# A change to a kernel

A Trainium2 kernel in raw Bass. Each change is traced through the code before it is run; then its result is given, and at the end why.

## The inputs

From the reference program:

~~~python
kernel_name = 'mk_sandwich_d1_jaxref_r8_24f7d8'
_drawn_inputs = setup_inputs
def setup_inputs(seed: int=0):
    np.random.seed(seed)
    _w = jnp.asarray
    def _L0_attn_setup():
        import jax, jax.numpy as jnp
        import numpy as np
        DILATION_RATE = 4
        SEGMENT_SIZE = 64
        key = jax.random.key(seed)
        x = jax.random.normal(key, (4, 1024, 128), dtype=jnp.float32)
        return {'x': x}
    _L0_attn_in = _L0_attn_setup()
    def _L0_ffn_setup():
        import math
        import jax, jax.numpy as jnp
        import numpy as np
        B, T, D, H, E, K, S = (4, 512, 128, 256, 16, 2, 2)
        ROUTE_SCALE = 1.0
        def _swiglu(x, w1, w3, w2):
            return jax.nn.silu(x @ w1) * (x @ w3) @ w2
        key = jax.random.key(seed)
        ks = jax.random.split(key, 9)
        s = 0.02
        return {'x': jax.random.normal(ks[0], (B, T, D), jnp.float32), 'gate_w': jax.random.normal(ks[1], (D, E), jnp.float32) * s, 'gate_b': jnp.zeros((E,), jnp.float32), 'ew1': jax.random.normal(ks[2], (E, D, H), jnp.float32) * s, 'ew3': jax.random.normal(ks[3], (E, D, H), jnp.float32) * s, 'ew2': jax.random.normal(ks[4], (E, H, D), jnp.float32) * s, 'sw1': jax.random.normal(ks[5], (S, D, H), jnp.float32) * s, 'sw3': jax.random.normal(ks[6], (S, D, H), jnp.float32) * s, 'sw2': jax.random.normal(ks[7], (S, H, D), jnp.float32) * s}
    _L0_ffn_in = _L0_ffn_setup()
    _d = {'L0_attn_x': _L0_attn_in['x'], 'L0_ffn_gate_w': _L0_ffn_in['gate_w'], 'L0_ffn_gate_b': _L0_ffn_in['gate_b'], 'L0_ffn_ew1': _L0_ffn_in['ew1'], 'L0_ffn_ew3': _L0_ffn_in['ew3'], 'L0_ffn_ew2': _L0_ffn_in['ew2'], 'L0_ffn_sw1': _L0_ffn_in['sw1'], 'L0_ffn_sw3': _L0_ffn_in['sw3'], 'L0_ffn_sw2': _L0_ffn_in['sw2']}
    _x0 = _d['L0_attn_x']
    _d['L0_attn_x'] = jax.random.normal(jax.random.fold_in(jax.random.key(seed), 1), (4, 512, 128), dtype=_x0.dtype)
    del _x0
    return _d
def setup_inputs(seed=0):
    import zlib
    import numpy as np
    out = dict(_drawn_inputs(seed))
    spreads = {'L0_ffn_gate_b': (0.0, 0.1)}
    factors = {}
    for name, (base, spread) in spreads.items():
        noise = np.random.default_rng([zlib.crc32(name.encode()), seed]).standard_normal(out[name].shape)
        drawn = base * np.exp(spread * noise) if base else spread * noise
        out[name] = jnp.asarray(drawn.astype(out[name].dtype))
    for name, factor in factors.items():
        out[name] = (out[name] * factor).astype(out[name].dtype)
    return out
~~~

## The kernel

This version passes the check below. Parts that the changes do not touch are left out, as marked.

~~~python
from contextlib import ExitStack
import concourse.bass as bass
import numpy as np
from concourse import mybir
B, T, D, E, H, S = 4, 512, 128, 16, 256, 2
N = B * T
NT = N // 128
CAP = 320
CH = 8
CW = N // CH
HB = H // 128
SLOT_ROWS = (128, 128, 64)
HW = 132
# ... lines 14 to 16 left out
SHIFT = tuple(32 - sum(BITS[:k + 1]) for k in range(len(BITS)))
PAIRS = 2 * NT
HALF_UPS = 32
EARLY_UPS = 4
BEFORE_SEARCH = 14
PER_DIGIT = 2
SU = S * HB
IN_SEARCH = BEFORE_SEARCH + PER_DIGIT * (len(BITS) - 1)
ZEROED = 64
AHEAD = 4
LISTS_AHEAD = 3
SCALED = (1, 2)
UNROLLED = 8
BY_SCALAR = 2
START = 4
C_ID, C_BLOCK, C_BEFORE, C_DELTA = 0, 128, 256, 384
C_IOTA = 512
C_EIX = C_IOTA + 384
# ... lines 35 to 41 stand in the diff
C_ALL = C_PAD + HW
def constants():
    c = np.zeros((128, C_ALL), np.float32)
    p = np.arange(128)
    c[:, C_ID:C_ID + 128] = np.eye(128)
    same = p[:, None] // CH == p[None, :] // CH
    c[:, C_BLOCK:C_BLOCK + 128] = same
    c[:, C_BEFORE:C_BEFORE + 128] = same & (p[:, None] < p[None, :])
    c[:, C_DELTA:C_DELTA + 128] = np.eye(128) - np.eye(128, k=1)
    c[:, C_IOTA:C_IOTA + 384] = np.arange(384)
    c[:, C_EIX:C_EIX + E] = np.arange(E)
    c[:, C_PLACE] = p // CH + 1
# ... lines 54 to 59 stand in the diff
    c[:, C_PAD + D] = -1.0
    return c
def build(nc, x, gate_w, gate_b, ew1, ew3, ew2, sw1, sw3, sw2, consts, out):
    f32, bf16, f16, i32 = mybir.dt.float32, mybir.dt.bfloat16, mybir.dt.float16, mybir.dt.int32
    ALU, ACT, AX = mybir.AluOpType, mybir.ActivationFunctionType, mybir.AxisListType.X
    v, s_, g_ = nc.vector, nc.scalar, nc.gpsimd
    ctx = ExitStack()
    with ctx:
        def sb(name, shape, dt=f32):
            return ctx.enter_context(nc.sbuf_tensor(name, shape, dt))
        def sem(name):
            return ctx.enter_context(nc.semaphore(name))
        htab = nc.dram_tensor("htab", [N + 1, HW], f32).ap()
        ytab = nc.dram_tensor("ytab", [2 * N, D], f32).ap()
# ... lines 74 to 79 left out
        cst = sb("cst", [128, C_ALL])
        xs_in = sb("x_in", [128, NT, D])
        xn = sb("xn", [128, NT, D + 2])
        y = sb("y", [128, 2 * NT, D])
        xnT, P = y[:, 0:NT, :], y[:, NT:2 * NT, :]
        x1 = sb("x1", [128, NT, D])
        h = sb("h", [128, NT, HW])
        hT = sb("hT", [128, NT * 128])
        ones = sb("ones", [128, 2])
        zeros = sb("zeros", [128, 512])
# ... lines 90 to 109 left out
        flip = sb("flip", [128, PAIRS], i32)
        code = sb("code", [128, PAIRS], i32)
        digit_i = sb("digit_i", [128, len(BITS), PAIRS], i32)
# ... lines 113 to 125 left out
        upper_i = sb("upper_i", [128, 1], i32)
        upper = sb("upper", [128, 1], i32)
        sign_i = sb("sign_i", [128, 1], i32)
        unflip = sb("unflip", [128, 1], i32)
        lower_i = sb("lower_i", [128, 1], i32)
        limit = sb("limit", [128, 1], i32)
# ... lines 132 to 136 left out
        beforef = cst[:, C_BEFORE:C_BEFORE + 128]
        deltah = sb("deltah", [128, 128], f16)
        ident = cst[:, C_ID:C_ID + 128]
# ... lines 140 to 145 left out
        elist = sb("elist", [128, E])
        e320 = sb("e320", [128, E + AHEAD])
        elist_i = sb("elist_i", [128, E + 1], i32)
        K = sb("K", [128, CW])
        junk = sb("junk", [128, 3, CW])
        above = sb("above", [128, CW])
        tot = sb("tot", [128, 2])
        ties = sb("ties", [128, CW])
        aboves = sb("aboves", [128, CW])
        tied = sb("tied", [128, CW])
# ... lines 156 to 159 left out
        R = sb("R", [128, CW + 1], f16)
        Dl = sb("Dl", [128, CW + 1], f16)
        w1s = sb("w1s", [128, S, H])
        w3s = sb("w3s", [128, S, H])
        w2s = sb("w2s", [128, S * HB, D])
        w2m = sb("w2m", [128, S * HB, D])
        upc = sb("upc", [128, 4 * SU, 512])
        gu = sb("gu", [128, 4 * SU, 512])
# ... lines 168 to 186 stand in the diff
        P_BANK, BASE_BANK = (4, 4, 7), 7
        G_BANK, U_BANK = (1, 2), (3, 5)
        UP_BANK = [3, 5, 6, 7, 0, 1, 2, 4] + [(3, 5, 0, 1)[u % 4] for u in range(HALF_UPS - 8)]
        GATE_PARTS, GATE_BANK = ((0, 3), (3, 4)), (2, 4)
        SUM_BANK = (4, 0, 7, 1)
        def group(b, last=False):
            return slice(8 * (b % 2) + b // 2, 8 * (b % 2) + 8, 2) if last else slice(4 * b, 4 * b + 4)
        def group_tiles(b, last=False):
            return range(NT)[group(b, last)]
        def attended_pair(t):
            return bank[4 + (t // 2) % 4][:, 0:2 * (D + 2)].rearrange("p (t d) -> p t d", t=2)
        def attended(t):
            return attended_pair(t)[:, t % 2, :]
        def of_slot(ap, j):
            return ap[:, bass.ds(j, 1)]
        def load_x(eng, r2):
            for half_ in range(2):
                a = CH // 2 * half_
                for rp in range(2):
                    eng.dma_start(tiles(xs_in)[r2][rp][:, a:a + CH // 2], tiled(x)[r2][rp][:, a:a + CH // 2]).then_inc(s_x[half_], 16)
        s_id, s_const, s_w, s_bias = sem("identity_loaded"), sem("constants_loaded"), sem("weights_loaded"), sem("bias_loaded")
        s_x = [sem("x_first_half_loaded"), sem("x_second_half_loaded")]
        s_zero, s_pad, s_hw = sem("zeros_set"), sem("pad_row_written"), sem("htab_written")
# ... lines 210 to 227 left out
        s_bcc, s_tok0, s_tkf = sem("digit_copied"), sem("first_tokens_of_slots"), sem("slot_positions")
        s_xg, s_kv, s_K = sem("gathered_rows_cleared"), sem("chosen_logits_ready"), sem("expert_major_copied")
        s_up, s_sil, s_gu, s_w2m = sem("shared_up_done"), sem("shared_silu_done"), sem("shared_gu_done"), sem("mean_w2_ready")
        s_eq, s_eqt, s_R, s_D, s_Dc = (sem("ties_counted"), sem("tie_totals"), sem("rows_ready"), sem("differences_ready"),
                                       sem("differences_copied"))
        s_ge, s_G, s_tok = sem("slots_compared"), sem("prefix_rows_ready"), sem("tokens_of_slots")
        s_wl = [sem(f"expert_weights{k}_loaded") for k in range(AHEAD)]
# ... lines 235 to 240 stand in the diff
        s_y1 = sem("expert_first_tile_copied")
        s_yl = [sem("y_of_even_tiles_loaded"), sem("y_of_odd_tiles_loaded")]
        s_y3 = sem("last_choices_added")
        s_sum = sem("result_summed")
        s_n4, s_fin, s_out = sem("result_normed"), sem("result_ready"), sem("out_written")
        s_v, s_dv = sem("vector_step"), sem("vector_end_step")
        counts_from_start = (s_gt, s_dst, s_yc, s_y1, s_gtc, s_eg, s_ed, s_tok, s_tok0, s_tkf, s_G)
        def places(eng, n, body, start=0):
            def from_(i, k):
                with eng.If(i + k < n):
                    body(i + k, k % AHEAD)
                    if k + 1 < UNROLLED:
# ... lines 253 to 262 stand in the diff
                eng.dma_start(tiles(y)[r2][rp], tiled(ytab[:, :])[r2][rp]).then_inc(s_yl[rp], 16)
        def store(eng, g, r2):
            eng.wait_ge(s_fin, g + 1) if g < B - 1 else eng.wait_ge(s_fin4, 1)
            a = group(g, True).start // 2
            eng.dma_start(tiled(out)[r2][g // 2][:, a:a + 4], tiles(res)[r2][g // 2][:, a:a + 4]).then_inc(s_out, 16)
        def in_use(eng):
            return eng.value_load(elist_i[0:1, E:E + 1], min_val=2, max_val=E)
        block = ctx.enter_context(nc.Block())
        @block.sync
        def _(sp):
            load_x(sp, 0)
# ... lines 274 to 279 stand in the diff
            sp.dma_start(w3s[:], sw3.rearrange("s d h -> d s h")).then_inc(s_w, 16)
            sp.dma_start(w2s[:], sw2.rearrange("s (k p) d -> p (s k) d", p=128)).then_inc(s_w, 16)
            sp.dma_start(bias[:], gate_b.rearrange("(o e) -> o e", o=1).broadcast_to([128, E])).then_inc(s_bias, 16)
            sp.wait_ge(s_const, 16)
            sp.dma_start(htab[N:N + 1, :], cst[0:1, C_PAD:C_PAD + HW]).then_inc(s_pad, 16)
            sp.wait_ge(s_h1, 1)
            for r2 in range(2):
                for rp in range(2):
                    sp.dma_start(tiled(htab[0:N, :])[r2][rp], tiles(h)[r2][rp]).then_inc(s_hw, 16)
            sp.wait_ge(s_list, 1)
            n = in_use(sp)
            def load_weights(j, k):
                e = sp.value_load(elist_i[0:1, bass.ds(j, 1)], min_val=0, max_val=E - 1)
                sp.wait_ge(s_ed, j + 1 - AHEAD + START)
                sp.dma_start(w1e[:, k], ew1[bass.ds(e, 1)].rearrange("o d h -> d (o h)")).then_inc(s_wl[k], 16)
                sp.dma_start(w3e[:, k], ew3[bass.ds(e, 1)].rearrange("o d h -> d (o h)")).then_inc(s_wl[k], 16)
                sp.dma_start(w2e[:, k], ew2[bass.ds(e, 1)].rearrange("o (k p) d -> p (o k) d", p=128)).then_inc(s_wl[k], 16)
            places(sp, n, load_weights)
            scattered(sp, n)
            load_results(sp, 0)
            for g in range(B - 1):
                store(sp, g, 0), store(sp, g, 1)
            store(sp, B - 1, 0)
            sp.wait_ge(s_out, 128)
        @block.gpsimd
        def _(pool):
            pool.memset(half[:], -0.5).then_inc(s_half, 1)
            pool.memset(zeros[:], 0.0).then_inc(s_zero, 1)
            g_.memset(xn[:, :, D:D + 2], 1.0)
            g_.memset(P, 0.0).then_inc(s_set, 1)
            pool.wait_ge(s_half, 1)
            def normalise(k, b, shifted):
# ... lines 312 to 314 left out
                g_.tensor_tensor(rstd[k][:, q], var[k][:, q], half[:], ALU.pow).then_inc(s_r[k], 1)
                if shifted:
                    pool.wait_ge(s_r[k], seen + 1)
                    g_.tensor_tensor(shift[k][:, q], nmean[k][:, q], rstd[k][:, q], ALU.mult).then_inc(s_r[k], 1)
# ... lines 319 to 326 left out
            g_.tensor_tensor(shift[1][:], mv[1][:, :, 0], rstd[1][:], ALU.mult).then_inc(s_sh1, 1)
            pool.wait_ge(s_const, 16)
            g_.tensor_copy(levels[:], cst[:, C_IOTA + 2:C_IOTA + 66])
            for m in range(3):
                g_.tensor_scalar(rows_of[:, m], cst[0:E, C_ROWS:C_ROWS + 128], float(1 << SHIFT[m] - 16), None, ALU.mult)
            pool.wait_ge(s_id, 16)
            g_.tensor_copy(id16[:], ident[0:E, 0:E]).then_inc(s_tables, 1)
            g_.tensor_copy(deltah[:], cst[:, C_DELTA:C_DELTA + 128])
            g_.memset(onesb[:], 1.0)
            g_.memset(ones[:], 1.0).then_inc(s_set, 1)
            pool.wait_ge(s_zero, 1)
            for k in range(8):
                pool.dma_start(ytab[N // 4 * k:N // 4 * (k + 1), :].rearrange("(p r) d -> p (r d)", p=128),
                               zeros[:, :]).then_inc(s_sct[k % 2], 16)
            g_.memset(xg[:], 0.0).then_inc(s_xg, 1)
            g_.memset(h[:, :, D + 3], 0.0)
            pool.wait_ge(s_kv, 1)
            g_.tensor_copy(h[:, :, D + 1:D + 3].rearrange("p t m -> p m t"), kv[:, :].rearrange("p (m t) -> p m t", m=2))
            g_.tensor_copy(h[:, :, D], pick[:, :, 0]).then_inc(s_h1, 1)
            pool.wait_ge(s_sct[1], ZEROED)
            pool.wait_ge(s_xg, 1)
            pool.wait_ge(s_pad, 16)
# ... lines 349 to 397 stand in the diff
                normalise(3, b, True)
                q = group(b, True)
                pool.wait_ge(s_r[3], 3 * b + 2)
                g_.tensor_tensor(shift[3][:, q], shift[3][:, q], shift[1][:, q], ALU.subtract).then_inc(s_r[3], 1)
        @block.scalar
        def _(ac):
            load_x(ac, 1)
            ac.dma_start(cst[:, 0:128], consts[:, 0:128]).then_inc(s_id, 16)
            def norm(k, t, dst_, src):
                return s_.activation(dst_, src, ACT.Identity, bias=shift[k][:, t:t + 1], scale=rstd[k][:, t:t + 1])
            def norm_x(b):
                ac.wait_ge(s_r[0], 2 * b + 2)
                for t in range(4 * b, 4 * b + 4):
                    last = norm(0, t, xn[:, t, 0:D], xs_in[:, t, :])
                last.then_inc(s_xn, 1)
            def copy_xT(b):
                ac.wait_ge(s_xt, b + 1)
                s_.activation(xnT[:, 4 * b:4 * b + 4, :], bank[b % 2][:, :], ACT.Identity).then_inc(s_xtc, 1)
            def exponentials(b):
                ac.wait_ge(s_sc, b + 1)
                ac.wait_ge(s_set, 1)
                sc4 = bank[2 + b % 2][:, :].rearrange("p (t k) -> p t k", t=4)
                for r2 in range(2):
                    q = slice(64 * r2, 64 * r2 + 64)
                    s_.activation(P[q, 4 * b:4 * b + 4, q], sc4[q, :, q], ACT.Exp, scale=float(D) ** -0.5).then_inc(s_ex, 1)
            def norm_h(b):
                ac.wait_ge(s_r[2], 2 * b + 2)
                for t in range(4 * b, 4 * b + 4):
                    last = norm(2, t, h[:, t, 0:D], x1[:, t, :])
                last.then_inc(s_h, 1)
            def copy_hT(b):
                ac.wait_ge(s_ht, b + 1)
                s_.activation(hT[:, 512 * b:512 * b + 512], bank[b % 2][:, :], ACT.Identity).then_inc(s_htc, 1)
            norm_x(0), norm_x(1), copy_xT(0), copy_xT(1), exponentials(0), exponentials(1), copy_xT(2)
            copy_xT(3), exponentials(2), exponentials(3)
            def gate_exponentials(part_):
                ac.wait_ge(s_lmx, part_ + 1)
                q = slice(4 * GATE_PARTS[part_][0], 4 * GATE_PARTS[part_][1])
                s_.activation(ex[:, q, :], sc[:, q, :], ACT.Exp).then_inc(s_gex, 1)
            ac.wait_ge(s_w, 64)
            s_.activation(w2m[:], w2s[:], ACT.Identity, scale=1.0 / S).then_inc(s_w2m, 1)
            def scale_attended(b):
                ac.wait_ge(s_r[1], b + 1)
                for t in group_tiles(b):
                    ins = s_.activation(x1[:, t, :], attended(t)[:, 0:D], ACT.Identity, scale=rstd[1][:, t:t + 1])
# ... lines 443 to 448 left out
            s_.preload_act_table(ACT.Silu)
            def activate_up(u):
                at, half_ = u // 2, slice(256 * (u % 2), 256 * (u % 2) + 256)
                ac.wait_ge(s_up, u + 1)
                s_.activation(gu[:, at, half_], bank[UP_BANK[u]][:, 0:256], ACT.Silu)
                s_.activation(upc[:, at, half_], bank[UP_BANK[u]][:, 256:512], ACT.Identity).then_inc(s_sil, 1)
            for u in range(HALF_UPS):
                activate_up(u)
                if u == BEFORE_SEARCH + 4 * PER_DIGIT - 1:
                    ac.wait_ge(s_kt, 1)
                    s_.activation(K[:, :].rearrange("p (q rp r2) -> p rp r2 q", rp=2, r2=2),
                                  bank[4][:, 0:CW].rearrange("p (rp r2 q) -> p rp r2 q", rp=2, r2=2), ACT.Identity).then_inc(s_K, 1)
            n = in_use(ac)
            def copy_gathered(j, k):
                ac.wait_ge(s_gt, j + 1 + START)
                s_.activation(xgT[:, k % 2], bank[0][:, 0:CAP], ACT.Identity).then_inc(s_gtc, 1)
            def hidden(j, k):
                for hb in range(HB):
                    ac.wait_ge(s_eu, 2 * j + hb + 1)
# ... lines 468 to 478 stand in the diff
            copy_gathered(0, 0)
            def expert(j, k):
                hidden(j, k)
                with ac.If(j + 1 < n):
                    copy_gathered(j + 1, (k + 1) % AHEAD)
                weigh(j, k)
            places(ac, n, expert)
            scattered(ac, n)
            load_results(ac, 1)
            for b in range(B - 1):
                ac.wait_ge(s_r[3], 3 * b + 3)
                for i, t in enumerate(group_tiles(b, True)):
                    last = norm(3, t, total[:, t, :], bank[SUM_BANK[b]][:, 128 * i:128 * i + 128])
                last.then_inc(s_n4, 1)
            ac.wait_ge(s_r[3], 3 * B)
            for i, t in enumerate(group_tiles(B - 1, True)):
                ac.wait_ge(s_last, i + 1)
                last = s_.activation(res[:, t, :], total[:, t, :], ACT.Identity, bias=shift[3][:, t:t + 1])
            last.then_inc(s_fin4, 1)
            store(ac, B - 1, 1)
        @block.vector
        def _(dv):
            done = [0]
            def link(ins):
                done[0] += 1
                ins.then_inc(s_v, 1)
                dv.wait_ge(s_v, done[0])
            def mark(ins):
                done[0] += 1
                ins.then_inc(s_v, 1)
# ... lines 509 to 514 left out
            def stats(k, b, src):
                for i, t in enumerate(group_tiles(b, k == 3)):
# ... lines 517 to 523 left out
                if k != 1:
                    v.tensor_scalar(nmean[k][:, q], mv[k][:, q, 0], -1.0, None, ALU.mult)
                    v.tensor_scalar(var[k][:, q], mv[k][:, q, 1], EPS, None, ALU.add).then_inc(s_var[k], 1)
# ... lines 527 to 532 left out
            for b in range(BY_SCALAR, B):
                dv.wait_ge(s_r[0], BY_SCALAR + b + 1)
                for t in group_tiles(b):
                    last = v.tensor_scalar(xn[:, t, 0:D], xs_in[:, t, :], mv[0][:, t, 0:1], rstd[0][:, t:t + 1],
                                           ALU.subtract, ALU.mult)
                last.then_inc(s_xnv, 1)
            def residual_stream(b, half_):
                if b in SCALED:
                    q = slice(4 * b + 2 * half_, 4 * b + 2 * half_ + 2)
# ... lines 542 to 547 left out
            for b in range(B + 1):
                if b < B:
# ... lines 550 to 556 left out
                    counted = mark(last)
                    dv.wait_ge(s_v, copied)
# ... lines 559 to 562 left out
                if b < B:
                    dv.wait_ge(s_v, counted)
# ... lines 565 to 569 left out
                if b < B:
                    dv.wait_ge(s_v, averaged)
                    v.tensor_tensor(var[1][:, q], lsq[:, q], mv[1][:, q, 1], ALU.add).then_inc(s_var[1], 1)
# ... lines 573 to 592 left out
            def centred(part_):
                q, logits, over_experts = part_of(part_)
                dv.wait_ge(s_v, wrote["largest", part_])
                v.tensor_tensor(sc[:, q, :], logits, over_experts(mx), ALU.subtract).then_inc(s_lmx, 1)
# ... lines 597 to 601 left out
            def inverted(part_):
                q, logits, over_experts = part_of(part_)
                dv.wait_ge(s_v, wrote["summed", part_])
                wrote["inverted", part_] = mark(v.reciprocal(inv[:, q], mx[:, q]))
            def divided(part_):
                q, logits, over_experts = part_of(part_)
                dv.wait_ge(s_v, wrote["inverted", part_])
                wrote["divided", part_] = mark(v.tensor_tensor(sc[:, q, :], ex[:, q, :], over_experts(inv), ALU.mult))
            def biased(part_):
                q, logits, over_experts = part_of(part_)
                dv.wait_ge(s_v, wrote["divided", part_])
                wrote["biased", part_] = mark(v.tensor_tensor(sc[:, q, :], sc[:, q, :],
                                                              over_tiles(bias[:], len(range(NT)[q])), ALU.add))
            def best(part_):
                dv.wait_ge(s_v, wrote["biased", part_])
# ... lines 617 to 619 left out
            def picked(part_, tiles_):
                dv.wait_ge(s_v, wrote["best", part_])
# ... lines 622 to 639 left out
            v.tensor_reduce(kv[:], prod[:], AX, ALU.add).then_inc(s_kv, 1)
# ... lines 641 to 665 left out
            def find(k):
                dv.wait_ge(s_cnt, k + 1)
                v.tensor_scalar(junk_d[:, 0, 0:1 << BITS[k]], counts(k), room[:, 0:1] if k else float(CAP), None,
                                ALU.is_ge, ALU.add, accum_out=found[:, k:k + 1]).then_inc(s_found, 1)
# ... lines 670 to 677 left out
            def match(k):
                dv.wait_ge(s_bc, k + 1)
                v.tensor_scalar(digit_of[:], bank[7][:, 0:E], 1.0, None, ALU.add).then_inc(s_bcc, 1)
                dv.wait_ge(s_bcc, k + 1)
                for c in range(2):
                    q = slice(NT * c, NT * c + NT)
# ... lines 684 to 694 left out
            v.scalar_tensor_tensor(asg[:], ohp[:, 0:NT, :], -0.5, ohp[:, NT:PAIRS, :], ALU.add, ALU.add).then_inc(s_asg, 1)
            find(2), leave(2), match(2), mask(3), reach(4)
            dv.wait_ge(s_asg, 1)
            for rp in range(2):
                last = v.scalar_tensor_tensor(wmP[:, rp, :, :].rearrange("p e c -> p c e"), asg[:, rp::2, :], -2 * UNASSIGNED,
                                              lg[:, rp::2, :], ALU.mult, ALU.min)
# ... lines 701 to 703 left out
            link(v.tensor_scalar(act[:], bank[2][:, 256:256 + E], 0.5 - N / 2, None, ALU.is_gt))
            v.tensor_tensor(used[:], act[:], cst[:, C_EIX:C_EIX + E], ALU.mult)
            link(v.tensor_tensor_scan(rank[:], ones[:, 0:1].broadcast_to([128, E]), act[:], 0.0, ALU.mult, ALU.add))
            link(v.scalar_tensor_tensor(at_place[:], rank[:], cst[:, C_PLACE:C_PLACE + 1], used[:], ALU.is_equal,
                                        ALU.mult, accum_out=lval[:, 0:1]))
            v.tensor_scalar(lspread[:], cst[:, C_SPREAD:C_SPREAD + E], lval[:, 0:1], None, ALU.mult).then_inc(s_lval, 1)
# ... lines 710 to 715 left out
            v.tensor_copy(R[:, CW:CW + 1], cst[:, C_CBASE:C_CBASE + 1])
# ... lines 717 to 723 left out
            v.tensor_scalar(above[:], K[:], least, None, ALU.is_gt, ALU.add, accum_out=tot[:, 0:1])
            v.tensor_scalar(ties[:], K[:], least, None, ALU.is_equal, ALU.add, accum_out=tot[:, 1:2]).then_inc(s_eq, 1)
            dv.wait_ge(s_eq, 1)
            one = ones[:, 0:1].broadcast_to([128, CW])
            v.tensor_tensor_scan(aboves[:], one, above[:], 0.0, ALU.mult, ALU.add)
            link(v.tensor_tensor_scan(tied[:], one, ties[:], 0.0, ALU.mult, ALU.add))
            v.tensor_scalar(e320[:, 0:E], bank[2][:, 272:272 + E], float(CAP), None, ALU.mult)
            v.tensor_copy(elist[:], bank[2][:, 272:272 + E])
            v.tensor_copy(elist_i[:, 0:E], bank[2][:, 272:272 + E]).then_inc(s_list, 1)
            dv.wait_ge(s_eqt, 1)
            v.tensor_scalar(rem[:], bank[6][:, 0:1], -1.0, float(CAP), ALU.mult, ALU.add)
            link(v.tensor_copy(offs[:], bank[6][:, 2:4]))
            v.tensor_scalar(off[:], offs[:, 1:2], rem[:, 0:1], offs[:, 0:1], ALU.min, ALU.add)
            link(v.tensor_scalar(tied[:], tied[:], offs[:, 1:2], rem[:, 0:1], ALU.add, ALU.min))
            v.scalar_tensor_tensor(R[:, 0:CW], aboves[:], offs[:, 0:1], tied[:], ALU.add, ALU.add).then_inc(s_R, 1)
            link(v.tensor_tensor(gstart[:], off[:], cst[:, C_GBASE:C_GBASE + 1], ALU.add))
            dv.wait_ge(s_list, 1)
            def compare(j, k):
# ... lines 742 to 793 stand in the diff
            def end_stats(b):
                dv.wait_ge(s_sum, b + 1)
                stats(3, b, lambda i, t: bank[SUM_BANK[b]][:, 128 * i:128 * i + 128])
            def residual(b):
                q = group(b, True)
                dv.wait_ge(s_n4, b + 1)
                v.tensor_tensor(res[:, q, :], total[:, q, :], x1[:, q, :], ALU.add).then_inc(s_fin, 1)
# ... lines 801 to 803 left out
            v.tensor_tensor(y[:, q, :], y[:, q, :], y[:, NT + q.start:NT + q.stop:2, :], ALU.add).then_inc(s_y3, 1)
            end_stats(2), end_stats(3), residual(0), residual(1)
            dv.wait_ge(s_r[3], 3 * B - 2)
            for i, t in enumerate(group_tiles(B - 1, True)):
                v.scalar_tensor_tensor(total[:, t, :], bank[SUM_BANK[B - 1]][:, 128 * i:128 * i + 128],
                                       rstd[3][:, t:t + 1], x1[:, t, :], ALU.mult, ALU.add).then_inc(s_last, 1)
            residual(2)
        @block.tensor
        def _(pe):
            t_ = nc.tensor
            def keep_clock(bank_, times):
                for _i in range(times):
                    t_.matmul(bank[bank_][:], idle[:, 0:128], idle[:], start=True, stop=True)
            def transpose_x(b):
# ... lines 818 to 822 left out
                for t in range(4):
                    last = t_.transpose(bank[b % 2][:, 128 * t:128 * t + 128], xn[:, 4 * b + t, 0:D], ident)
                last.then_inc(s_xt, 1)
            def scores(b):
# ... lines 827 to 829 left out
                for t in range(4):
                    xt = xnT[:, 4 * b + t, :]
                    last = t_.matmul(bank[2 + b % 2][:, 128 * t:128 * t + 128], xt, xt, start=True, stop=True)
                last.then_inc(s_sc, 1)
            def attend(b):
# ... lines 835 to 837 left out
                for t in range(4 * b, 4 * b + 4):
                    last = t_.matmul(attended(t), P[:, t, :], xn[:, t, :], start=True, stop=True)
                last.then_inc(s_pv, 1)
            def transpose_h(b):
                pe.wait_ge(s_h, b + 1) if b < B - 1 else pe.wait_ge(s_hv, 1)
                pe.wait_ge(s_htc, b - 1) if b >= 2 else pe.wait_ge(s_xtc, b + 3)
                for t in range(4):
                    last = t_.transpose(bank[b % 2][:, 128 * t:128 * t + 128], h[:, 4 * b + t, 0:D], ident)
                last.then_inc(s_ht, 1)
            def gate(b):
                pe.wait_ge(s_htc, b + 1)
                part_ = b // 3
                for t in range(4 * b, 4 * b + 4):
                    at = E * (t - 4 * GATE_PARTS[part_][0])
                    last = t_.matmul(bank[GATE_BANK[part_]][:, at:at + E], hT[:, 128 * t:128 * t + 128], gw[:],
# ... lines 853 to 865 left out
            def up_gate(u):
                c, k, at = u // (2 * SU), u // 2 % SU, 512 * (u // (2 * SU)) + 256 * (u % 2)
# ... lines 868 to 876 left out
            def up_linear(u):
                k, at = u // 2 % SU, 512 * (u // (2 * SU)) + 256 * (u % 2)
                t_.matmul(bank[UP_BANK[u]][:, 256:512], w3s[:, k // HB, 128 * (k % HB):128 * (k % HB) + 128],
                          hT[:, at:at + 256], start=True, stop=True).then_inc(s_up, 1)
# ... lines 881 to 904 left out
            def down(t, k):
                g, i = 2 * (t % 2) + t // 8, t // 2 % 4
                t_.matmul(bank[SUM_BANK[g]][:, 128 * i:128 * i + 128],
# ... lines 908 to 929 left out
            def beside(k):
                first = BEFORE_SEARCH + PER_DIGIT * k
                up_gate(first), broadcast(k)
                if k == 4:
                    threshold(0)
                up_linear(first), ups(first + 1, first + PER_DIGIT)
# ... lines 936 to 940 left out
            for t in range(NT):
                last = t_.matmul(bank[2][:, 256:256 + E], onesb[:], asg[:, t, :], start=t == 0, stop=t == NT - 1)
# ... lines 943 to 946 left out
            for rp in range(2):
                last = t_.transpose(bank[4][:, 128 * rp:128 * rp + 128],
                                    wmP[:, rp, :, :].rearrange("p e c -> p (e c)"), ident)
# ... lines 950 to 954 left out
            t_.matmul(bank[2][:, 272:272 + E], onesb[:], lspread[:], start=True, stop=True).then_inc(s_spread, 1)
# ... lines 956 to 958 left out
            t_.matmul(bank[6][:, 0:2], cst[:, C_BLOCK:C_BLOCK + 128], tot[:], start=True, stop=True)
            t_.matmul(bank[6][:, 2:4], beforef, tot[:], start=True, stop=True).then_inc(s_eqt, 1)
# ... lines 961 to 963 left out
            t_.matmul(bank[6][:, 0:CW + 1], deltah[:], R[:], start=True, stop=True).then_inc(s_D, 1)
            pe.wait_ge(s_Dc, 1)
            def prefixes(j, k):
                pe.wait_ge(s_ge, j + 1)
# ... lines 968 to 975 stand in the diff
            ups(done_ups + 4, done_ups + 5)
            prefixes(1, 1)
            ups(done_ups + 5, done_ups + 6)
            with pe.If(n > 2):
# ... lines 980 to 990 stand in the diff
                pe.wait_ge(s_gtc, j + 1 + START)
                pe.wait_ge(s_eg, 2 * j + START)
                for hb in range(HB):
                    t_.matmul(bank[G_BANK[hb]][:, 0:CAP], w1e[:, k, 128 * hb:128 * hb + 128], xgT[:, k % 2], start=True, stop=True)
                    t_.matmul(bank[U_BANK[hb]][:, 0:CAP], w3e[:, k, 128 * hb:128 * hb + 128], xgT[:, k % 2],
                              start=True, stop=True).then_inc(s_eu, 1)
            def expert_down(j, k):
                pe.wait_ge(s_yc, j + START)
# ... lines 999 to 1006 stand in the diff
            transpose_gathered(0, 0)
            def expert(j, k):
                expert_up(j, k)
                with pe.If(j + LISTS_AHEAD < n):
                    prefixes(j + LISTS_AHEAD, k + LISTS_AHEAD)
                with pe.If(j + 1 < n):
                    transpose_gathered(j + 1, (k + 1) % AHEAD)
                expert_down(j, k)
            places(pe, n, expert)
            pe.wait_ge(s_eg, 2 * n + START)
# ... lines 1017 to 1023 left out
            for g in range(B):
# ... lines 1025 to 1029 left out
                for i, t in enumerate(group_tiles(g, True)):
                    for c in range(choices):
                        last = t_.matmul(bank[SUM_BANK[g]][:, 128 * i:128 * i + 128], ident, y[:, c * NT + t, :],
# ... lines 1033 to 1036 left out
def kernel(**inputs):
# ... lines 1038 to 1043 left out
    for name in _INS:
        a = _np.ascontiguousarray(inputs[name])
        if name == "L0_attn_x":
            a = a.reshape(N, D)
# ... lines 1048 to 1051 left out
    args.append(nc.dram_tensor("out_0", (N, D), _mybir.dt.float32, kind="ExternalOutput").ap())
    build(nc, *args)
    r = _run(nc, [arrays], core_ids=[0])
    return r.results[0]["out_0"].reshape(B, T, D)
~~~

## The check

Each version is built for the chip and then run in the instruction-level simulator with its race detector on. The run must end, and the outputs must be finite and agree with the reference within bounds. A version can fail by a data race, a semaphore race, a deadlock, NaN or inf, wrong values, a read of memory that it has not written, or a refusal by the build. The simulator fills memory that was never written with NaN and refuses most reads of bytes that still belong to an earlier tile.

## Change 1, to the kernel above

~~~diff
--- before.py
+++ after.py
@@ -35,7 +35,7 @@
 C_PLACE = C_EIX + E
 C_SPREAD = C_PLACE + 1
 C_SLOT = C_SPREAD + E
-C_GBASE = C_SLOT + 3
+C_GBASE = C_SLOT + 4
 C_CBASE = C_GBASE + 1
 C_ROWS = C_CBASE + 1
 C_PAD = C_ROWS + 128
@@ -54,6 +54,7 @@
     c[:, C_SPREAD:C_SPREAD + E] = p[:, None] == CH * np.arange(E)
     for k in range(3):
         c[:, C_SLOT + k] = p + 128 * k
+    c[:, C_SLOT + 3] = p + CAP - 128
     c[:, C_GBASE] = CAP * (p // CH)
     c[:, C_CBASE] = CW * (p % CH)
     c[:E, C_ROWS:C_ROWS + 128] = p[None, :] // CH == np.arange(E)[:, None]
@@ -168,19 +169,19 @@
         ge = sb("ge", [128, 2, 384], f16)
         tok = sb("tok", [128, 3 * (E + AHEAD + 1)], i32)
         tokf = sb("tokf", [128, 3 * (E + AHEAD + 1)])
-        idx = sb("idx", [128, AHEAD, 3], i32)
+        idx = sb("idx", [128, AHEAD * 3], i32)
         ne1 = sb("ne1", [128, AHEAD, 3])
-        dst = sb("dst", [128, AHEAD, 3], i32)
+        dst = sb("dst", [128, AHEAD * 3], i32)
         wdiff = sb("wdiff", [128, AHEAD, 3])
         wslot = sb("wslot", [128, AHEAD, 3])
-        xg = sb("xg", [128, AHEAD, 3, HW])
+        xg = sb("xg", [128, AHEAD * 3, HW])
         w1e = sb("w1e", [128, AHEAD, H])
         w3e = sb("w3e", [128, AHEAD, H])
         w2e = sb("w2e", [128, AHEAD, HB, D])
         xgT = sb("xgT", [128, 2, CAP])
         sile = sb("sile", [128, HB, CAP])
         gue = sb("gue", [128, HB, CAP])
-        ye = sb("ye", [128, 2, 3, D])
+        ye = sb("ye", [128, AHEAD * 3, D])
         total = xn[:, :, 0:D]
         res = xs_in
         bank = [ctx.enter_context(nc.psum_tensor(f"bank{i}", [128, 512], f32)) for i in range(8)]
@@ -235,6 +236,8 @@
         s_gat = [sem(f"rows{k}_gathered") for k in range(AHEAD)]
         s_sct = [sem("rows_scattered_even"), sem("rows_scattered_odd")]
         s_idx, s_dst = sem("index_copied"), sem("destinations_ready")
+        s_idx2 = sem("paired_index_copied")
+        s_lone = sem("last_third_tile_scattered")
         s_gt, s_gtc = sem("gathered_transposed"), sem("gathered_T_copied")
         s_eu, s_es, s_eg, s_ed, s_yc = (sem("expert_up_done"), sem("expert_silu_done"), sem("expert_gu_done"),
                                         sem("expert_down_done"), sem("expert_out_copied"))
@@ -253,10 +256,26 @@
                         from_(i, k + 1)
             with eng.Fori(start, E - UNROLLED + 1 + start, UNROLLED) as i:
                 from_(i, 0)
+        def columns(k):
+            first = 3 * k - k % 2
+            return slice(first, first + 3)
+        def full_columns(k):
+            return slice(3 * k, 3 * k + 2)
+        def paired_column(k):
+            return 3 * (k - k % 2) + 2
+        def place_of(m, k):
+            return 3 * k + m if m < 2 else paired_column(k)
+        def own_rows(m, k):
+            return slice(0, SLOT_ROWS[m]) if m < 2 or not k % 2 else slice(128 - SLOT_ROWS[m], 128)
+        def slots(m, k):
+            return slice(128 * m, 128 * m + 128) if m < 2 or not k % 2 else slice(CAP - 128, CAP)
+        def gathered(j, k):
+            return loaded(j, k) if not k % 2 else 32 // AHEAD * (j - k) + 32
         def loaded(j, k):
             return 48 // AHEAD * (j - k) + 48
         def scattered(eng, n):
-            eng.wait_ge(s_sct[0], 48 * ((n + 1) // 2) + ZEROED)
+            eng.wait_ge(s_lone, 16)
+            eng.wait_ge(s_sct[0], 32 * ((n + 1) // 2) + ZEROED)
             eng.wait_ge(s_sct[1], 48 * (n // 2) + ZEROED)
         def load_results(eng, r2):
             for rp in range(2):
@@ -274,6 +293,7 @@
             for s in counts_from_start:
                 sp.sem_inc(s, START)
             sp.sem_inc(s_idx, AHEAD + 1)
+            sp.sem_inc(s_idx2, AHEAD)
             sp.dma_start(cst[:, 128:C_ALL], consts[:, 128:C_ALL]).then_inc(s_const, 16)
             sp.dma_start(gw[:], gate_w).then_inc(s_w, 16)
             sp.dma_start(w1s[:], sw1.rearrange("s d h -> d s h")).then_inc(s_w, 16)
@@ -349,49 +369,80 @@
             pool.wait_ge(s_list, 1)
             n = in_use(pool)
             last_token, last_result = pool.to_reg(N), pool.to_reg(2 * N - 1)
+            def gather_rows(rows_at, place, counted):
+                g_.indirect_dma_start(
+                    out=xg[:, place, :], out_offset=None, in_=htab[:, :],
+                    in_offset=bass.IndirectOffsetOnAxis(ap=rows_at, axis=0),
+                    bounds_check=last_token, oob_is_err=False).then_inc(s_gat[counted], 16)
             def gather(j, k):
                 pool.wait_ge(s_gt, j + 1 - AHEAD + START)
                 pool.wait_ge(s_dst, j + 1 - AHEAD + START)
                 early = isinstance(j, int)
                 if early:
-                    rows_at = tok[:, 3 * j:3 * j + 3]
+                    rows_at = tok[:, 3 * j:3 * j + 2]
                 else:
                     pool.wait_ge(s_tok, j + 1 + START)
-                    rows_at = idx[:, k]
-                    g_.tensor_copy(rows_at, tok[:, bass.ds(3 * j, 3)]).then_inc(s_idx, 1)
+                    rows_at = idx[:, 3 * k:3 * k + 2]
+                    g_.tensor_copy(rows_at, tok[:, bass.ds(3 * j, 2)]).then_inc(s_idx, 1)
                 pool.wait_ge(s_hw, 64)
                 if not early:
                     pool.wait_ge(s_idx, j + 1)
-                for m, rows in enumerate(SLOT_ROWS):
-                    if early and m < 2:
+                for m in range(2):
+                    if early:
                         pool.wait_ge((s_tok0, s_tok)[m], j + 1 + START)
-                    g_.indirect_dma_start(
-                        out=xg[0:rows, k, m, :], out_offset=None, in_=htab[:, :],
-                        in_offset=bass.IndirectOffsetOnAxis(ap=rows_at[0:rows, m:m + 1], axis=0),
-                        bounds_check=last_token, oob_is_err=False).then_inc(s_gat[k], 16)
+                    gather_rows(rows_at[:, m:m + 1], 3 * k + m, k)
+            def gather_pair(j, k):
+                pool.wait_ge(s_gt, j + 2 - AHEAD + START)
+                pool.wait_ge(s_dst, j + 2 - AHEAD + START)
+                if isinstance(j, int) and j == 0:
+                    pool.wait_ge(s_tok, 2 + START)
+                else:
+                    with pool.If(j + 1 < n):
+                        pool.wait_ge(s_tok, j + 2 + START)
+                early = isinstance(j, int)
+                if early:
+                    rows_at = tok[:, 3 * j + 2:3 * j + 3]
+                else:
+                    rows_at = idx[:, 3 * k + 2:3 * k + 3]
+                    g_.tensor_copy(rows_at, tok[:, bass.ds(3 * j + 2, 1)]).then_inc(s_idx2, 2)
+                pool.wait_ge(s_hw, 64)
+                if not early:
+                    pool.wait_ge(s_idx2, j)
+                gather_rows(rows_at, 3 * k + 2, k)
+            def scatter_rows(rows, place, signal):
+                g_.indirect_dma_start(
+                    out=ytab[:, :], out_offset=bass.IndirectOffsetOnAxis(ap=dst[0:rows, place:place + 1], axis=0),
+                    in_=ye[0:rows, place, :], in_offset=None,
+                    bounds_check=last_result, oob_is_err=False).then_inc(signal, 16)
             def scatter(j, k):
                 this = pool.compute_val(j + 1 + START)
                 pool.wait_ge(s_sct[0], ZEROED)
                 pool.wait_ge(s_dst, this)
                 pool.wait_ge(s_y1, this)
-                for m, rows in enumerate(SLOT_ROWS):
-                    if m == 1:
-                        pool.wait_ge(s_sct[1], ZEROED)
-                        pool.wait_ge(s_yc, this)
-                    g_.indirect_dma_start(
-                        out=ytab[:, :], out_offset=bass.IndirectOffsetOnAxis(ap=dst[0:rows, k, m:m + 1], axis=0),
-                        in_=ye[0:rows, k % 2, m, :], in_offset=None,
-                        bounds_check=last_result, oob_is_err=False).then_inc(s_sct[k % 2], 16)
-            gather(0, 0), gather(1, 1)
-            for k in range(2, AHEAD):
-                with pool.If(n > k):
-                    gather(k, k)
+                scatter_rows(128, place_of(0, k), s_sct[k % 2])
+                pool.wait_ge(s_sct[1], ZEROED)
+                pool.wait_ge(s_yc, this)
+                scatter_rows(128, place_of(1, k), s_sct[k % 2])
+                if k % 2:
+                    scatter_rows(128, paired_column(k), s_sct[1])
+                    with pool.If(j + 2 > n):
+                        pool.sem_inc(s_lone, 16)
+                else:
+                    with pool.If(j + 2 > n):
+                        scatter_rows(64, paired_column(k), s_lone)
+            gather(0, 0), gather_pair(0, 0), gather(1, 1)
+            with pool.If(n > 2):
+                gather(2, 2), gather_pair(2, 2)
+            with pool.If(n > 3):
+                gather(3, 3)
             with pool.If(n > AHEAD):
-                gather(AHEAD, 0)
+                gather(AHEAD, 0), gather_pair(AHEAD, 0)
             def scatter_and_gather(j, k):
                 scatter(j, k)
                 with pool.If(j + AHEAD + 1 < n):
                     gather(j + AHEAD + 1, (k + 1) % AHEAD)
+                    if k % 2:
+                        gather_pair(j + AHEAD + 1, (k + 1) % AHEAD)
             places(pool, n, scatter_and_gather)
             pool.wait_ge(s_sh1, 1)
             for b in range(B):
@@ -468,11 +519,12 @@
                     s_.activation(sile[:, hb], bank[G_BANK[hb]][:, 0:CAP], ACT.Silu).then_inc(s_es, 1)
             def weigh(j, k):
                 ac.wait_ge(s_ed, j + 1 + START)
-                ac.wait_ge(s_sct[k % 2], 24 * (j - k % 2) + ZEROED)
                 ac.wait_ge(s_dst, j + 1 + START)
-                for m, rows in enumerate(SLOT_ROWS):
-                    last = s_.activation(ye[0:rows, k % 2, m], bank[6][0:rows, 128 * m:128 * m + 128], ACT.Identity,
-                                         scale=wslot[0:rows, k, m:m + 1])
+                for m in range(3):
+                    own, place = own_rows(m, k), place_of(m, k)
+                    at = place - columns(k).start
+                    last = s_.activation(ye[own, place], bank[6][own, 128 * m:128 * m + 128], ACT.Identity,
+                                         scale=wslot[own, k, at:at + 1])
                     if m == 0:
                         last.then_inc(s_y1, 1)
                 last.then_inc(s_yc, 1)
@@ -742,52 +794,68 @@
                 dv.wait_ge(s_G, j - 1 + START)
                 v.tensor_scalar(ge[:, k % 2], cst[:, C_IOTA:C_IOTA + 384], of_slot(e320, j), gstart[:, 0:1],
                                 ALU.add, ALU.is_ge).then_inc(s_ge, 1)
-            def positions(j, m):
+            def positions(j, m, k):
                 at = 256 * (m % 2)
-                v.tensor_scalar(junk[:, m], bank[P_BANK[m]][:, at:at + CW], cst[:, C_SLOT + m:C_SLOT + m + 1],
+                slot = C_SLOT + (3 if m == 2 and k % 2 else m)
+                v.tensor_scalar(junk[:, m], bank[P_BANK[m]][:, at:at + CW], cst[:, slot:slot + 1],
                                 bank[BASE_BANK][:, 256 + m:257 + m], ALU.is_le, ALU.add,
                                 accum_out=tokf[:, bass.ds(3 * j + m, 1)]).then_inc(s_tkf, 1)
             def indices(j, m, count_):
                 dv.wait_ge(s_tkf, 3 * j + m + count_ + START)
                 return v.tensor_copy(tok[:, bass.ds(3 * j + m, count_)], tokf[:, bass.ds(3 * j + m, count_)])
-            def tokens(j):
+            def tokens(j, k):
                 dv.wait_ge(s_G, j + 1 + START)
-                positions(j, 0), positions(j, 1)
+                positions(j, 0, k), positions(j, 1, k)
                 indices(j, 0, 1).then_inc(s_tok0, 1)
-                positions(j, 2)
-                indices(j, 1, 2).then_inc(s_tok, 1)
+                positions(j, 2, k)
+                if k % 2 == 0:
+                    indices(j, 1, 2).then_inc(s_tok, 1)
+                else:
+                    indices(j, 1, 1)
+                    dv.wait_ge(s_tkf, 3 * j + 3 + START)
+                    v.tensor_copy(tok[64:128, bass.ds(3 * j - 1, 1)], tokf[64:128, bass.ds(3 * j + 2, 1)]).then_inc(s_tok, 1)
             compare(0, 0)
             dv.wait_ge(s_D, 1)
             v.tensor_copy(Dl[:], bank[6][:, 0:CW + 1]).then_inc(s_Dc, 1)
             compare(1, 1)
             n = in_use(dv)
-            tokens(0)
+            tokens(0, 0)
             with dv.If(n > 2):
                 compare(2, 0)
-            tokens(1)
+            tokens(1, 1)
             with dv.If(n > 2):
-                tokens(2)
+                tokens(2, 2)
             steps = done[0]
             def expert(j, k):
                 with dv.If(j + LISTS_AHEAD < n):
                     compare(j + LISTS_AHEAD, k + LISTS_AHEAD)
-                dv.wait_ge(s_gat[k], loaded(j, k))
-                v.tensor_scalar(ne1[:, k], xg[:, k, :, D], of_slot(elist, j), None, ALU.not_equal)
-                v.tensor_tensor(wdiff[:, k], xg[:, k, :, D + 2], xg[:, k, :, D + 1], ALU.subtract).then_inc(s_v, 3)
+                dv.wait_ge(s_gat[k], gathered(j, k))
+                mine = columns(k)
+                v.tensor_scalar(ne1[:, k], xg[:, mine, D], of_slot(elist, j), None, ALU.not_equal)
+                v.tensor_tensor(wdiff[:, k], xg[:, mine, D + 2], xg[:, mine, D + 1], ALU.subtract).then_inc(s_v, 3)
                 dv.wait_ge(s_v, steps + 6 * j + 3)
                 v.tensor_tensor(wdiff[:, k], wdiff[:, k], ne1[:, k], ALU.mult).then_inc(s_v, 3)
                 dv.wait_ge(s_v, steps + 6 * j + 6)
                 dv.wait_ge(s_yc, j + 1 - AHEAD + START)
-                v.tensor_tensor(wslot[:, k], wdiff[:, k], xg[:, k, :, D + 1], ALU.add)
-                dv.wait_ge(s_sct[k % 2], 24 * (j - k % 2) + 48 - 24 * AHEAD + ZEROED)
+                v.tensor_tensor(wslot[:, k], wdiff[:, k], xg[:, mine, D + 1], ALU.add)
+                if k % 2 == 0:
+                    dv.wait_ge(s_sct[0], 16 * j + 32 - 16 * AHEAD + ZEROED)
+                    dv.wait_ge(s_sct[1], 24 * j + 48 - 24 * AHEAD + ZEROED)
+                else:
+                    dv.wait_ge(s_sct[1], 24 * j + 24 - 24 * AHEAD + ZEROED)
                 dv.wait_ge(s_tok, j + 1 + START)
-                v.scalar_tensor_tensor(dst[:, k], ne1[:, k], float(N), tok[:, bass.ds(3 * j, 3)],
-                                       ALU.mult, ALU.add).then_inc(s_dst, 1)
+                full, paired, own = full_columns(k), paired_column(k), own_rows(2, k)
+                first = k % 2
+                v.scalar_tensor_tensor(dst[:, full], ne1[:, k, first:first + 2], float(N), tok[:, bass.ds(3 * j, 2)],
+                                       ALU.mult, ALU.add)
+                third = paired - columns(k).start
+                v.scalar_tensor_tensor(dst[own, paired:paired + 1], ne1[own, k, third:third + 1], float(N),
+                                       tok[own, bass.ds(3 * j + paired - 3 * k, 1)], ALU.mult, ALU.add).then_inc(s_dst, 1)
                 for hb in range(HB):
                     dv.wait_ge(s_es, 2 * j + hb + 1)
                     v.tensor_tensor(gue[:, hb], sile[:, hb], bank[U_BANK[hb]][:, 0:CAP], ALU.mult).then_inc(s_eg, 1)
                 with dv.If(j + LISTS_AHEAD < n):
-                    tokens(j + LISTS_AHEAD)
+                    tokens(j + LISTS_AHEAD, k + LISTS_AHEAD)
             places(dv, n, expert)
             for at in range(4 * SU):
                 v.tensor_tensor(gu[:, at, :], gu[:, at, :], upc[:, at, :], ALU.mult).then_inc(s_gu, 1)
@@ -968,8 +1036,8 @@
                 pe.wait_ge(s_tok, j + START)
                 for m in range(3):
                     at = 256 * (m % 2)
-                    t_.matmul(bank[P_BANK[m]][:, at:at + CW], ge[:, k % 2, 128 * m:128 * m + 128], Dl[:, 0:CW], start=True, stop=True)
-                    last = t_.matmul(bank[BASE_BANK][:, 256 + m:257 + m], ge[:, k % 2, 128 * m:128 * m + 128], Dl[:, CW:CW + 1],
+                    t_.matmul(bank[P_BANK[m]][:, at:at + CW], ge[:, k % 2, slots(m, k)], Dl[:, 0:CW], start=True, stop=True)
+                    last = t_.matmul(bank[BASE_BANK][:, 256 + m:257 + m], ge[:, k % 2, slots(m, k)], Dl[:, CW:CW + 1],
                                      start=True, stop=True)
                 last.then_inc(s_G, 1)
             prefixes(0, 0)
@@ -980,11 +1048,11 @@
                 prefixes(2, 0)
             ups(done_ups + 6, HALF_UPS)
             def transpose_gathered(j, k):
-                pe.wait_ge(s_gat[k], loaded(j, k))
+                pe.wait_ge(s_gat[k], gathered(j, k))
                 pe.wait_ge(s_gtc, j + START)
                 for m, rows in enumerate(SLOT_ROWS):
-                    last = t_.transpose(bank[0][:, 128 * m:128 * m + rows], xg[0:rows, k, m, 0:D],
-                                        ident[0:rows, 0:rows])
+                    own = own_rows(m, k)
+                    last = t_.transpose(bank[0][:, 128 * m:128 * m + rows], xg[own, place_of(m, k), 0:D], ident[own, own])
                 last.then_inc(s_gt, 1)
             def expert_up(j, k):
                 pe.wait_ge(s_wl[k], loaded(j, k))
@@ -999,8 +1067,8 @@
                 for hb in range(HB):
                     pe.wait_ge(s_eg, 2 * j + hb + 1 + START)
                     for m in (0, 2, 1):
-                        rows = SLOT_ROWS[m]
-                        last = t_.matmul(bank[6][0:rows, 128 * m:128 * m + 128], gue[:, hb, 128 * m:128 * m + rows],
+                        rows = own_rows(m, k).stop
+                        last = t_.matmul(bank[6][0:rows, 128 * m:128 * m + 128], gue[:, hb, slots(m, k)][:, 0:rows],
                                          w2e[:, k, hb, :], start=m == 0 and hb == 0, stop=m == 1 and hb == HB - 1)
                 last.then_inc(s_ed, 1)
             pe.wait_ge(s_sil, HALF_UPS)
~~~

### Trace

1. The hunks in order:
   - Constants: one more slot column, `p + CAP - 128`; `C_GBASE` and everything behind it move by one.
   - Buffers: `idx`, `dst`, `xg` flattened to 12 places; `ye` grows from 2×3 to 12.
   - Semaphores: `s_idx2` (preset 4) and `s_lone`.
   - Helpers: `columns`, `place_of`, `own_rows`, `slots`, `gathered`, and new totals in `scattered`.
   - Pool: gathers two tiles per expert plus one shared third tile per pair; scatters the third tile with the odd expert, or alone on `s_lone`.
   - ACT: `weigh` loses its `s_sct` wait.
   - DVE: `positions`, `tokens`, `expert` with new waits and `dst` writes.
   - PE: `prefixes`, `transpose_gathered`, `expert_down` take `slots` and `own_rows`.

2. Places. For k = 0..3, `columns` gives 0-2, 2-4, 6-8, 8-10; `full_columns` gives 0-1, 3-4, 6-7, 9-10; the paired column is 2, 2, 8, 8. For odd k, `place_of(0,k) - columns(k).start` is 1, m = 1 gives 2, m = 2 gives 0. `ne1[:, k, first:first+2]` with first = 1 and `third` = 0 match. The token column for odd k is 3j-1, which `tokens` writes on rows 64:128.

3. Slots. Odd m = 2 uses slots 192..319 on partitions 0..127, so rows 64..127 are slots 256..319; `C_SLOT + 3` holds p+192, the same numbers. Does `gue[:, hb, slots(m, k)]` overrun for even k? It names 256:384 of a dimension of 320 and then takes 0:64. With Python slice clamping this is 256:320. How the builder treats the inner slice is not shown, so no verdict rests on it. Rows 0:64 all lie within CAP.

4. PE. The odd third transpose has 64 rows at partition 64 with `ident[64:128, 64:128]`, a legal row start. Its predecessor in bank 0 uses all 128 rows, so these are not disjoint row tiles of one mode. In `expert_down`, `start` is only at m = 0, hb = 0, over all four quadrants; the first m = 2 write, now 128 rows for odd k, finds clear bits and overwrites, the second adds. ACT reads rows 64:128 of that tile, which are written.

5. Gather counts. Even k receives 48 per turn, odd k 32; `gathered` gives j=0: 48, j=4: 96, j=1: 32, j=5: 64. The odd expert's third tile was counted on the even semaphore, which PE and DVE both awaited one expert earlier. Refill: `gather_pair(4, 0)` waits for `s_gt` and `s_dst` at 2+START, hence both readers of column 2 are through. `s_idx2`: preset 4, first runtime pair j = 6 makes 6 and waits for 6; j = 8 makes 8.

6. Could the new pair waits deadlock? `gather_pair(2,2)` needs `tokens(3)`, the end of DVE expert 0, which needs gathers 0 only. `gather_pair(4,0)` needs `tokens(5)` in expert 2; gathers 0-3 and pair 2 are already issued, and expert 2's scatter thresholds equal ZEROED. `gather_pair(6,2)` at Pool trip 1 needs `tokens(7)` in expert 4; its thresholds are 32+64 on `s_sct[0]` and 48+64 on `s_sct[1]`, both from scatters 0 and 1, already issued. Trip 3's pair 8 needs expert 6, whose scatters 2 and 3 are issued. The cycle stays open.

7. Final counts. For n = 16, each even scatter posts 32 and each odd one 48: totals 256 and 384, equal to `scattered`. `s_lone` gets exactly one 16, by `sem_inc` at odd j = 15, or by a DMA for an odd n. The totals agree.

8. Reuse of `ye` and `dst`. For even j, `16 * j + 32 - 16 * AHEAD` is all even scatters through j-4, and `24 * j + 48 - 24 * AHEAD` all odd ones through j-3. For odd j the count reaches j-4. The numbers are right if no later scatter has posted. Earlier, `ac.wait_ge(s_sct[k % 2], 24 * (j - k % 2) + ZEROED)` in `weigh` held expert j's output, hence its scatter through `s_y1`, until scatter j-2 had fully landed. So two scatters of one parity never overlapped. That wait is gone. Does something else keep them apart?

9. Middle trip. Expert 4 on DVE waits for `s_sct[0]` ≥ 32+64. Scatter 2 follows `gather_pair(6,2)` on Pool, whose `s_tok` wait is met only after expert 4 has passed that threshold. The accidental order holds while pairs remain: scatter 10 follows pair 14, which waits for `tokens(15)` at the end of expert 12.

10. Last trips, n = 16. Pool trip 10 issues scatter 10 and gather 15, waiting for `s_tok` at 16+START, from expert 12. Trips 11 onward fail `j + AHEAD + 1 < n`, so no gather or pair wait remains. Scatter 12 waits for `s_sct[0]` ≥ ZEROED, `s_dst` and `s_y1`/`s_yc` at 13+START. None says scatter 10 has landed.

11. Expert 14 on DVE waits for `s_sct[0]` ≥ 16·14+32-64 = 192 above 64: scatters 0, 2, ..., 10. `weigh(12)` precedes `hidden(13)` on ACT, and DVE needs `s_es` of expert 13 before it reaches expert 14. Scatter 12 can therefore be in flight while DVE still waits, along with scatter 10. Its increments can fill the missing ones of scatter 10.

12. Does one queue close this? The Trainium skill's DMA page on why a DMA increments by 16 states that two DMAs in flight sharing a semaphore can let an earlier one's threshold pass early; its ordering section says sharing a queue does not order completion. So no. The odd side has the same shape: expert 14 waits for 288 above 64 (scatters 1..11), while scatter 13 needs only `s_dst` and `s_yc` at 14+START, available before DVE passes.

13. Consequence: after the ambiguous wait DVE rewrites `dst` columns 6 and 7, and `weigh(14)` rewrites `ye` 6 and 7, the operands of scatter 10. The data race follows from the same wait; the semaphore is met first. The values would likely be right under usual timing, since scatter 10 is issued well before expert 14.

14. Weighing. Index maps, counts, slot table and prologue close. The fault is the removed ACT wait, replaced by pair waits that run out in the tail. For 16 active experts it stands on the printed lines; whether the detector reports it depends on ordering increments by proof rather than by times. The forecast is a semaphore race on `s_sct` at expert 14, with a pass as the main alternative.

Verdict before the run: it fails with a semaphore race (chance of passing: 42 in 100).

### Result

The version was refused by the build.

~~~text
IndexError: slice (Some(256), Some(384), None) for dimension 2 is out of range [0, 320] for [128, 2, 320]
  line 258, in places: from_(i, 0)
  line 254, in from_: body(i + k, k % AHEAD)
  line 1082, in expert: expert_down(j, k)
  line 1071, in expert_down: last = t_.matmul(bank[6][0:rows, 128 * m:128 * m + 128], gue[:, hb, slots(m, k)][:, 0:rows],
~~~

## Trying a fix

Step 3 named the slice but left its effect open. In `expert_down`, `slots(2, 0)` is 256:384, while `gue` holds `CAP` = 320 slots, so the builder refuses it before the second slice `0:rows` can apply. The third operand must end at 320; `ge` has 384 and needs no change.

~~~diff
--- before.py
+++ after.py
@@ -1069,5 +1069,6 @@
                     for m in (0, 2, 1):
                         rows = own_rows(m, k).stop
-                        last = t_.matmul(bank[6][0:rows, 128 * m:128 * m + 128], gue[:, hb, slots(m, k)][:, 0:rows],
+                        first = slots(m, k).start
+                        last = t_.matmul(bank[6][0:rows, 128 * m:128 * m + 128], gue[:, hb, first:first + rows],
                                          w2e[:, k, hb, :], start=m == 0 and hb == 0, stop=m == 1 and hb == HB - 1)
                 last.then_inc(s_ed, 1)
~~~

For even k the third operand becomes 256:320 with 64 rows, for odd k 192:320 with 128 rows; both end at 320 and match the output rows. No count, wait or buffer changes. The run now tests the `s_sct` waits of steps 10 to 13. Overlapping scatters 10 and 12 at expert 14 remain the main risk, so a pass is only moderately likely. Chance of passing: 58 in 100.

The patched version failed with a semaphore race.

~~~text
SemaphoreRace: DVE (I-4228) waits for semaphore $181 rows_scattered_even >= 96, which can be met by Pool (I-517) (incremented it to 80), Pool (I-520) (incremented it to 96) and also by Pool (I-621) (incremented it to 112), Pool (I-624) (incremented it to 128): on hardware the wait may pass after either.
~~~

### A second try, on top of the first

The first fault is gone and one it hid now shows. 96 is expert 4's `16 * j + 32 - 16 * AHEAD + ZEROED` on the DVE: scatter 0 raises the count from 64 to 80 and 96, scatter 2 to 112 and 128. Only the wait for `s_tok` in `gather_pair(6, 2)` would order scatter 2 behind expert 4, and it needs n > 7. So n is likely 5 to 7, and the tail that steps 10 to 13 put at expert 14 comes here. Removing the `s_sct` wait in `weigh` set it off. Each scatter must follow the landing of its parity's last one. A wait on Pool supplies that for both parities and leaves `weigh` free: earlier increments are 16 * j for even j, 24 * (j - 1) for odd.

~~~diff
--- before.py
+++ after.py
@@ -420,4 +420,5 @@
                 pool.wait_ge(s_dst, this)
                 pool.wait_ge(s_y1, this)
+                pool.wait_ge(s_sct[k % 2], (24 if k % 2 else 16) * (j - k % 2) + ZEROED)
                 scatter_rows(128, place_of(0, k), s_sct[k % 2])
                 pool.wait_ge(s_sct[1], ZEROED)
~~~

Before scatter 2 Pool waits for 96, before scatter 3 for 112, exactly what scatters 0 and 1 complete. Every increment that a DVE wait leaves uncounted then follows the counted ones, for any n. Pool waits only for its own issued DMAs, so no cycle is added; `s_lone` and the totals in `scattered` stay. What remains is a later fault behind expert 4, in the odd n tail or the shared third tiles, so a pass is likely but not certain. Chance of passing: 77 in 100.

The patched version passed the check.

The run confirms both repairs for the check; on a chip it was not run. Neither the odd-parity wait nor a larger n was tested alone. The patch cures the race, giving up the overlap of same-parity scatters; later Pool gathers queue behind the wait. "third operand" is false: it is `gue`, the first input. "Every increment" is false at expert 0: it waits for `s_sct[0]` ≥ 32 while zeroing counts to 64. No scatter has been issued on which that wait could guard `dst`, so the reuse of `dst` and `ye` does not rest on it. "Each scatter must follow the landing" is stricter than the rule: a scatter ordered after the DVE wait that leaves it uncounted is safe too.

## Why change 1 failed

Two faults were present. The first is a rule that the refusal shows: a slice of an access pattern must lie inside its dimension and is not clamped as a Python list slice would be. Each subscript of a chain is judged alone. Before the change the line wrote `128 * m:128 * m + rows`, which fits.

The second is a rule of counts. A wait for at least a count names particular DMAs only if every increment it leaves uncounted is ordered after the wait or after the counted ones. Otherwise a later DMA's increments can stand in for those of one that has not landed. The Trainium skill's DMA page says this of two DMAs in flight on one semaphore.

`ac.wait_ge(s_sct[k % 2], 24 * (j - k % 2) + ZEROED)` in `weigh` protected the DVE waits before the change. It kept an expert's output, and through `s_y1` its scatter, behind the landing of the scatter two experts earlier. The larger `ye` made it look like a mere buffer guard.

On a chip. The build refuses this version, so no program exists and nothing reaches a chip.

The trace in hindsight. Step 3 stood on the deciding expression, then said "With Python slice clamping this is 256:320" and set the question aside as "not shown". The printed shape `gue = sb("gue", [128, HB, CAP])` and the even branch of `slots` give the overrun on the first trip. An operand slice that exceeds its tensor should have ranked first, since the build meets it before any semaphore exists at run time. Step 14 is wrong to say that the index maps close, and its forecast names a fault that the build never reached.

The semaphore race of steps 8 to 13 was real, and the second run showed it after the slice was mended. Step 8 named the right line. Steps 10 and 11 took n = 16 and so placed the race at expert 14, while the run reported it at expert 4. Step 9 called the middle trip ordered without testing the guards `j + AHEAD + 1 < n` and `j + 1 < n` for a smaller n. The number of experts in use is data, so the tail has to be tried for each n.

The patched version does not lean on the pair waits. Pool holds each scatter until the last one of its parity has landed, so the order no longer depends on n.

To carry over. When a helper's slice is reused on several tensors, check each subscript in a chain against that tensor's own dimension for every branch of the helper. The builder refuses an inner slice past the end even if the next subscript would narrow it. When a wait that looks like a buffer guard is removed, ask which counts on a shared semaphore it kept apart, and test the tail for every trip count.
